# A change to a kernel

A Trainium2 kernel in Tile. Each change is traced through the code before it is run; then its result is given, and at the end why.

## The reference

~~~python
import numpy as np
import jax
import jax.numpy as jnp
def _softmax(x, axis=-1):
    return jax.nn.softmax(x, axis=axis)
def _gelu(x):
    return jax.nn.gelu(x, approximate=True)
def _silu(x):
    return jax.nn.silu(x)
def _sigmoid(x):
    return jax.nn.sigmoid(x)
def _layernorm(x, axis=-1, eps=1e-05):
    m = jnp.mean(x, axis=axis, keepdims=True)
    v = jnp.var(x, axis=axis, keepdims=True)
    return (x - m) / jnp.sqrt(v + eps)
def _scatter_add(tgt, idx, src, axis=0):
    return tgt.at[idx].add(src)
def _segment_sum(src, seg, n):
    return jax.ops.segment_sum(src, seg, n)
kernel_name = 'mk_gnn_preln_d2_gnn_r16_b816f7'
def setup_inputs(seed: int=0):
    np.random.seed(seed)
    _w = jnp.asarray
    def _rec_inputs():
        import jax
        import jax.numpy as jnp
        _gk = jax.random.key(seed)
        x = -0.000202 + 1 * jax.random.normal(jax.random.fold_in(_gk, 1), (6250, 128), jnp.float32)
        _s = jax.random.randint(jax.random.fold_in(_gk, 2), (100000,), 0, 6250, jnp.int32)
        _d = jax.random.randint(jax.random.fold_in(_gk, 3), (100000,), 0, 6250, jnp.int32)
        _loop = jnp.arange(6250, dtype=jnp.int32)
        src = jnp.concatenate([_s, _d, _loop])
        dst = jnp.concatenate([_d, _s, _loop])
        _o = jnp.argsort(dst, stable=True)
        src = src[_o]
        dst = dst[_o]
        return (x, src, dst)
    x, src, dst = _rec_inputs()
    def _L0_gnn_setup():
        import jax, jax.numpy as jnp
        import numpy as np
        N = 3125
        E = 50000
        D = 128
        L = 2
        EPS = 1e-05
        def _layer_norm(y, g, b):
            mu = jnp.mean(y, axis=-1, keepdims=True)
            var = jnp.mean((y - mu) ** 2, axis=-1, keepdims=True)
            return (y - mu) * jax.lax.rsqrt(var + EPS) * g + b
        key = jax.random.key(seed)
        ks = jax.random.split(key, 16)
        x = jax.random.normal(ks[0], (N, D), dtype=jnp.float32)
        edge_index = jax.random.randint(ks[1], (2, E), 0, N, dtype=jnp.int64)
        s = 1.0 / np.sqrt(D)
        s2 = 1.0 / np.sqrt(2 * D)
        return {'x': x, 'edge_index': edge_index, 'W_enc': jax.random.normal(ks[2], (D, D), jnp.float32) * s, 'b_enc': jnp.zeros((D,), jnp.float32), 'msg_W1': jax.random.normal(ks[3], (L, D, 2 * D), jnp.float32) * s2, 'msg_b1': jnp.zeros((L, D), jnp.float32), 'msg_W2': jax.random.normal(ks[4], (L, D, D), jnp.float32) * s, 'msg_b2': jnp.zeros((L, D), jnp.float32), 'upd_W': jax.random.normal(ks[5], (L, D, 2 * D), jnp.float32) * s2, 'upd_b': jnp.zeros((L, D), jnp.float32), 'ln_g': jnp.ones((L, D), jnp.float32), 'ln_b': jnp.zeros((L, D), jnp.float32), 'W_out': jax.random.normal(ks[6], (D, D), jnp.float32) * s, 'b_out': jnp.zeros((D,), jnp.float32)}
    _L0_gnn_all = _L0_gnn_setup()
    _L0_gnn_in = {k: v for k, v in _L0_gnn_all.items() if k in ('W_enc', 'b_enc', 'msg_W1', 'msg_b1', 'msg_W2', 'msg_b2', 'upd_W', 'upd_b', 'ln_g', 'ln_b', 'W_out', 'b_out')}
    del _L0_gnn_all
    def _L1_gnn_setup():
        import jax, jax.numpy as jnp
        import numpy as np
        NUM_LAYERS = 3
        HIDDEN = 128
        N_NODES = 3125
        N_EDGES = 37500
        key = jax.random.key(seed)
        ks = jax.random.split(key, 5)
        x = jax.random.normal(ks[0], (N_NODES, HIDDEN), dtype=jnp.float32)
        edge_index = jax.random.randint(ks[1], (2, N_EDGES), 0, N_NODES, dtype=jnp.int32)
        scale = 1.0 / np.sqrt(HIDDEN)
        Wl = jax.random.uniform(ks[2], (NUM_LAYERS, HIDDEN, HIDDEN), jnp.float32, -scale, scale)
        bl = jnp.zeros((NUM_LAYERS, HIDDEN), dtype=jnp.float32)
        Wr = jax.random.uniform(ks[3], (NUM_LAYERS, HIDDEN, HIDDEN), jnp.float32, -scale, scale)
        return {'x': x, 'edge_index': edge_index, 'Wl': Wl, 'bl': bl, 'Wr': Wr}
    _L1_gnn_all = _L1_gnn_setup()
    _L1_gnn_in = {k: v for k, v in _L1_gnn_all.items() if k in ('Wl', 'bl', 'Wr')}
    del _L1_gnn_all
    return {'x': x, 'src': src, 'dst': dst, 'L0_gnn_W_enc': _L0_gnn_in['W_enc'], 'L0_gnn_b_enc': _L0_gnn_in['b_enc'], 'L0_gnn_msg_W1': _L0_gnn_in['msg_W1'], 'L0_gnn_msg_b1': _L0_gnn_in['msg_b1'], 'L0_gnn_msg_W2': _L0_gnn_in['msg_W2'], 'L0_gnn_msg_b2': _L0_gnn_in['msg_b2'], 'L0_gnn_upd_W': _L0_gnn_in['upd_W'], 'L0_gnn_upd_b': _L0_gnn_in['upd_b'], 'L0_gnn_ln_g': _L0_gnn_in['ln_g'], 'L0_gnn_ln_b': _L0_gnn_in['ln_b'], 'L0_gnn_W_out': _L0_gnn_in['W_out'], 'L0_gnn_b_out': _L0_gnn_in['b_out'], 'L1_gnn_Wl': _L1_gnn_in['Wl'], 'L1_gnn_bl': _L1_gnn_in['bl'], 'L1_gnn_Wr': _L1_gnn_in['Wr']}
def reference(x, src, dst, L0_gnn_W_enc, L0_gnn_b_enc, L0_gnn_msg_W1, L0_gnn_msg_b1, L0_gnn_msg_W2, L0_gnn_msg_b2, L0_gnn_upd_W, L0_gnn_upd_b, L0_gnn_ln_g, L0_gnn_ln_b, L0_gnn_W_out, L0_gnn_b_out, L1_gnn_Wl, L1_gnn_bl, L1_gnn_Wr):
    import jax
    import jax.numpy as jnp
    def _L0_gnn_ref(x, edge_index, W_enc, b_enc, msg_W1, msg_b1, msg_W2, msg_b2, upd_W, upd_b, ln_g, ln_b, W_out, b_out):
        import jax, jax.numpy as jnp
        import numpy as np
        N = 3125
        E = 50000
        D = 128
        L = 2
        EPS = 1e-05
        def _layer_norm(y, g, b):
            mu = jnp.mean(y, axis=-1, keepdims=True)
            var = jnp.mean((y - mu) ** 2, axis=-1, keepdims=True)
            return (y - mu) * jax.lax.rsqrt(var + EPS) * g + b
        h = x @ W_enc.T + b_enc
        row, col = (edge_index[0], edge_index[1])
        n_layers = msg_W1.shape[0]
        for l in range(n_layers):
            m = jnp.concatenate([h[row], h[col]], axis=-1)
            m = jax.nn.relu(m @ msg_W1[l].T + msg_b1[l])
            m = m @ msg_W2[l].T + msg_b2[l]
            agg = jax.ops.segment_sum(m, col, num_segments=h.shape[0])
            upd = jnp.concatenate([h, agg], axis=-1) @ upd_W[l].T + upd_b[l]
            h = _layer_norm(h + upd, ln_g[l], ln_b[l])
        return h @ W_out.T + b_out
    def _L1_gnn_ref(x, edge_index, Wl, bl, Wr):
        import jax, jax.numpy as jnp
        import numpy as np
        NUM_LAYERS = 3
        HIDDEN = 128
        N_NODES = 3125
        N_EDGES = 37500
        src = edge_index[0]
        dst = edge_index[1]
        n = x.shape[0]
        deg = jax.ops.segment_sum(jnp.ones(src.shape[0], dtype=x.dtype), dst, num_segments=n)
        inv_deg = (1.0 / jnp.maximum(deg, 1.0))[:, None]
        h = x
        for i in range(NUM_LAYERS):
            agg = jax.ops.segment_sum(h[src], dst, num_segments=n) * inv_deg
            h = agg @ Wl[i].T + bl[i] + h @ Wr[i].T
            if i < NUM_LAYERS - 1:
                h = jax.nn.relu(h)
        return h
    edge_index = jnp.stack([src, dst])
    h = jnp.maximum(_layernorm(x, axis=-1), 0.0)
    x = x + _L0_gnn_ref(h, edge_index, L0_gnn_W_enc, L0_gnn_b_enc, L0_gnn_msg_W1, L0_gnn_msg_b1, L0_gnn_msg_W2, L0_gnn_msg_b2, L0_gnn_upd_W, L0_gnn_upd_b, L0_gnn_ln_g, L0_gnn_ln_b, L0_gnn_W_out, L0_gnn_b_out)
    h = jnp.maximum(_layernorm(x, axis=-1), 0.0)
    x = x + _L1_gnn_ref(h, edge_index, L1_gnn_Wl, L1_gnn_bl, L1_gnn_Wr)
    return x
_drawn_inputs = setup_inputs
def setup_inputs(seed=0):
    import zlib
    import numpy as np
    out = dict(_drawn_inputs(seed))
    spreads = {'L0_gnn_b_enc': (0.0, 0.1),
     'L0_gnn_msg_b1': (0.0, 0.1),
     'L0_gnn_msg_b2': (0.0, 0.1),
     'L0_gnn_upd_b': (0.0, 0.8),
     'L0_gnn_ln_g': (1.0, 0.2),
     'L0_gnn_ln_b': (0.0, 0.1),
     'L0_gnn_b_out': (0.0, 0.1),
     'L1_gnn_bl': (0.0, 0.1)}
    factors = {}
    for name, (base, spread) in spreads.items():
        noise = np.random.default_rng([zlib.crc32(name.encode()), seed]).standard_normal(out[name].shape)
        drawn = base * np.exp(spread * noise) if base else spread * noise
        out[name] = jnp.asarray(drawn.astype(out[name].dtype))
    for name, factor in factors.items():
        out[name] = (out[name] * factor).astype(out[name].dtype)
    return out
~~~

## The kernel

This version passes the check below.

~~~python
from contextlib import ExitStack
import concourse.bass as bass
import concourse.tile as tile
from concourse import mybir
from concourse._compat import with_exitstack
from concourse.bass import ds
from concourse.masks import make_identity
F32 = mybir.dt.float32
BF16 = mybir.dt.bfloat16
F32R = mybir.dt.float32r
U8 = mybir.dt.uint8
F16 = mybir.dt.float16
I32 = mybir.dt.int32
AF = mybir.ActivationFunctionType
OP = mybir.AluOpType
AX = mybir.AxisListType
PSUM = bass.MemoryType.PSUM
DRAM = bass.MemoryType.DRAM
D = 128
B = 128
C = 36
STEP = 16
G = 13
FAR = 8192
EPS = 1e-5
ENC, OUT = 0, 11
A1, B1, W2, UH, UA = ([1 + 5 * l + k for l in range(2)] for k in range(5))
WL, WR = ([12 + 2 * l + k for l in range(3)] for k in range(2))
W2R = [18, 19]
NW = 20
C_ENC, C_OUT = 0, 9
C_B2, C_UB, C_G, C_B = ([1 + 4 * l + k for l in range(2)] for k in range(4))
C_BL = [10, 11, 12]
NV = 13
R_B1, R_UB, R_OUT, R_BL = [0, 1], [2, 3], 4, [5, 6, 7]
NR = 8
@with_exitstack
def gnn_kernel(ctx: ExitStack, tc: tile.TileContext, x, src, dst, weights, columns, rows, out, edges):
    nc = tc.nc
    dram = ctx.enter_context(tc.tile_pool(name="dram", bufs=1, space=DRAM))
    const = ctx.enter_context(tc.tile_pool(name="const", bufs=1))
    ident = const.tile([D, D], F32, name="ident")
    make_identity(nc, ident)
    miss_i = const.tile([1, 1], I32, name="miss_i")
    fast(tc, dram, ident, miss_i, x, src, dst, weights, columns, rows, out, edges)
    tc.strict_bb_all_engine_barrier()
    missed = nc.values_load(miss_i[0:1, 0:1], min_val=0, max_val=1,
                            skip_runtime_bounds_check_because="a comparison's result")
    with tc.If(missed > 0):
        general(tc, dram, ident, x, src, dst, weights, columns, rows, out)
def fast(tc, dram, ident, miss_i, x, src, dst, weights, columns, rows, out, edges):
    nc = tc.nc
    N = x.shape[0]
    NB = N // B
    NK = NB + 1
    NOUT = out.shape[0]
    EP = dst.shape[1] * 128
    edg = dram.tile([EP, 4], F16, name="edg")
    cnt = dram.tile([NB, B, NB, B], U8, name="cnt")
    svd = dram.tile([NB, NK * 2, B], BF16, name="svd")
    ohd = dram.tile([NB, B, NK * B], BF16, name="ohd")
    x1d = dram.tile([N, D], F32, name="x1d")
    with ExitStack() as ctx:
        keep = ctx.enter_context(tc.tile_pool(name="keep", bufs=1))
        psum = ctx.enter_context(tc.tile_pool(name="psum", bufs=1, space=PSUM))
        def one_hots(to, v):
            n = v.shape[1] // 2
            nc.vector.tensor_tensor(to, v.rearrange("p (r e) -> p r e", e=2).unsqueeze(2).to_broadcast([B, n, B, 2]),
                                    iota_2.unsqueeze(1).to_broadcast([B, n, B, 2]), OP.is_equal)
        def bank(name="mm"):
            return psum.tile([B, 512], F32, name=name, bufs=3 if name == "pe" else 1)
        first = [ENC, A1[0], B1[0], A1[1], B1[1], OUT, WL[0], WR[0], WL[1], WR[1], WL[2], WR[2]]
        at = {k: i for i, k in enumerate(first)}
        wt = keep.tile([D, len(first), D], F32, name="wt")
        col = keep.tile([D, NV], F32, name="col")
        row = keep.tile([B, NR, D], F32, name="row")
        nc.sync.dma_start(col, columns)
        nc.sync.dma_start(row, rows.to_broadcast([B, NR, D]))
        for k, i in at.items():
            nc.sync.dma_start(wt[:, i, :], weights[:, k, :])
        ident_b = keep.tile([B, B], BF16, name="ident_b")
        nc.vector.tensor_copy(ident_b, ident)
        eps = keep.tile([B, 1], F32, name="eps")
        nc.vector.memset(eps, EPS)
        iota_f = keep.tile([B, B], F32, name="iota_f")
        nc.gpsimd.iota(iota_f, pattern=[[1, B]], base=1, channel_multiplier=0, allow_small_or_imprecise_dtypes=True)
        iota = keep.tile([B, B], F16, name="iota")
        nc.vector.tensor_copy(iota, iota_f)
        iota_2 = keep.tile([B, B, 2], F16, name="iota_2")
        nc.vector.tensor_copy(iota_2, iota_f.unsqueeze(2).to_broadcast([B, B, 2]))
        iota_ck = keep.tile([B, C, NB], F16, name="iota_ck")
        nc.vector.tensor_copy(iota_ck, iota_f[:, :NB].unsqueeze(1).to_broadcast([B, C, NB]))
        part = keep.tile([B, 1], F32, name="part")
        nc.gpsimd.iota(part, pattern=[[0, 1]], base=1, channel_multiplier=1, allow_small_or_imprecise_dtypes=True)
        before = keep.tile([B, B], F16, name="before")
        nc.vector.tensor_scalar(before, iota_f, part, None, op0=OP.is_gt)
        upto = keep.tile([B, B], F16, name="upto")
        nc.vector.tensor_scalar(upto, iota_f, part, -1.0, op0=OP.is_ge, op1=OP.mult)
        ones_f = keep.tile([B, B], F32, name="ones_f")
        nc.vector.memset(ones_f, 1.0)
        a3, h2 = [None, None], [None, None]
        right = ExitStack()
        a3[0] = right.enter_context(tc.tile_pool(name="a3_0", bufs=1, side="right")).tile([B, NB, 3, D], BF16, name="a3_0")
        hT = keep.tile([D, N], F32, name="hT")
        deg = keep.tile([B, NB], F32, name="deg")
        inv = keep.tile([B, NB], F32, name="inv")
        start_i = keep.tile([1, NB], I32, name="start_i")
        w2ua = keep.tile([D, 2, D], F32, name="w2ua")
        uh1 = keep.tile([D, 2, D], F32, name="uh1")
        b2ua = keep.tile([B, 2, D], F32, name="b2ua")
        with tc.tile_pool(name="pre", bufs=1) as pre:
            n = dst.shape[1]
            tab = pre.tile([128, n, 4], F16, name="tab")
            for k, e in ((1, dst), (0, src)):
                v = pre.tile([128, n], I32, name="v", bufs=2)
                nc.sync.dma_start(v, e)
                for j, (op, by) in enumerate(((OP.arith_shift_right, 7), (OP.bitwise_and, B - 1))):
                    q = pre.tile([128, n], I32, name="q", bufs=2)
                    nc.vector.tensor_scalar(q, v, by, None, op0=op)
                    nc.scalar.activation(tab[:, :, 2 * j + k], q, AF.Copy, bias=0.0 if (k, j) == (1, 0) else 1.0)
            nc.sync.dma_start(edg.rearrange("(p j) k -> p j k", p=128), tab)
            m = n // STEP
            smp = tab.rearrange("p (m s) k -> p m s k", s=STEP)[:, :, 0, 1]
            less = pre.tile([128, NB, m], F16, name="less")
            wno = pre.tile([128, NB], F16, name="wno")
            nc.vector.tensor_scalar_add(wno, iota_f[:, :NB], -1.0)
            nc.vector.tensor_tensor(less, smp.unsqueeze(1).to_broadcast([128, NB, m]),
                                    wno.unsqueeze(2).to_broadcast([128, NB, m]), OP.is_lt)
            tot = pre.tile([128, NB], F32, name="tot")
            nc.vector.tensor_reduce(tot, less, AX.X, OP.add)
            p = bank()
            nc.tensor.matmul(p[:, :NB], ones_f, tot, start=True, stop=True)
            st = pre.tile([1, NB], F32, name="st")
            nc.vector.tensor_scalar(st, p[0:1, :NB], float(STEP), -float(STEP), op0=OP.mult, op1=OP.add)
            nc.vector.tensor_scalar(st, st, 0.0, float(EP - C * 128), op0=OP.max, op1=OP.min)
            nc.vector.tensor_copy(start_i, st)
            uw = pre.tile([D, 3, 2, D], F32, name="uw")
            for l in range(2):
                for j, k in enumerate((W2R[l], UA[l], UH[l])):
                    nc.sync.dma_start(uw[:, j, l, :], weights[:, k, :])
                p = bank()
                nc.tensor.matmul(p[:, :D], uw[:, 0, l, :], uw[:, 1, l, :], start=True, stop=True)
                b2 = pre.tile([D, B], F32, name="b2")
                nc.vector.tensor_copy(b2, col[:, C_B2[l]:C_B2[l] + 1].to_broadcast([D, B]))
                nc.tensor.matmul(p[:, D:2 * D], b2, uw[:, 1, l, :], start=True, stop=True)
                nc.vector.tensor_copy(w2ua[:, l, :], p[:, :D])
                nc.vector.tensor_copy(b2ua[:, l, :], p[:, D:2 * D])
                nc.vector.tensor_add(uh1[:, l, :], uw[:, 2, l, :], ident)
        work = ctx.enter_context(tc.tile_pool(name="work", bufs=2))
        def split(to, p):
            r = work.tile([B, D], F32, name="rest")
            nc.scalar.copy(to[:, 0], p)
            nc.vector.tensor_tensor(r, p, to[:, 0], OP.subtract)
            nc.vector.tensor_copy(to[:, 1], r)
            nc.vector.tensor_tensor(to[:, 2], r, to[:, 1], OP.subtract)
        def normalized(y):
            s = work.tile([B, 6], F32, name="bn_s")
            nc.vector.bn_stats(s, y)
            a = work.tile([B, 2], F32, name="bn_a")
            nc.vector.bn_aggr(a, s)
            r = work.tile([B, 1], F32, name="bn_r")
            nc.scalar.activation(r, a[:, 1:2], AF.Sqrt, bias=eps)
            nc.vector.reciprocal(r, r)
            z = work.tile([B, D], F32, name="z")
            nc.vector.tensor_scalar(z, y, a[:, 0:1], r, op0=OP.subtract, op1=OP.mult)
            return z
        def nodes(w):
            return slice(w * B, (w + 1) * B)
        def source_rows(w, l, to):
            p = bank()
            nc.tensor.matmul(p[:, :D], hT[:, nodes(w)], wt[:, at[A1[l]], :], start=True, stop=True)
            split(to[:, w], p[:, :D])
        def target_rows(w, l):
            p = bank()
            nc.tensor.matmul(p[:, :D], hT[:, nodes(w)], wt[:, at[B1[l]], :], start=True, stop=True)
            b = work.tile([B, D], F32, name="b")
            nc.vector.tensor_add(b, p[:, :D], row[:, R_B1[l], :])
            t = work.tile([B, 3, D], BF16, name="b3")
            split(t, b)
            return t
        def mean_rows(w, l, u, to):
            nc.scalar.activation(to[:, w, 0, :], u, AF.Relu)
            nc.vector.scalar_tensor_tensor(to[:, w, 1, :], u, 0.0, to[:, w, 0, :].bitcast(F32),
                                           op0=OP.max, op1=OP.subtract)
            p = bank()
            nc.tensor.transpose(p[:, :B], u, ident)
            t = work.tile([D, B], F32, name="uT")
            nc.scalar.activation(t, p[:, :B], AF.Relu)
            yield
            q = bank()
            nc.tensor.matmul(q[:, :D], t, wt[:, at[WR[l]], :], start=True, stop=True)
            nc.vector.tensor_add(hT[:, nodes(w)], q[:, :D], row[:, R_BL[l], :])
            yield
        with tc.tile_pool(name="enc", bufs=2) as enc:
            for g in range(0, NB, 4):
                k = min(4, NB - g)
                xr = enc.tile([B, 4, D], F32, name="xr")
                nc.sync.dma_start(xr[:, :k, :], x[g * B:(g + k) * B, :].rearrange("(k p) f -> p k f", p=B))
                pz = bank("pe")
                for j in range(k):
                    nc.tensor.transpose(pz[:, j * B:(j + 1) * B], normalized(xr[:, j, :]), ident)
                zT = enc.tile([D, 4 * B], F32, name="zT")
                nc.scalar.activation(zT[:, :k * B], pz[:, :k * B], AF.Relu)
                ph = bank("pe")
                nc.tensor.matmul(ph[:, :k * B], wt[:, at[ENC], :], zT[:, :k * B], start=True, stop=True)
                nc.scalar.activation(hT[:, g * B:(g + k) * B], ph[:, :k * B], AF.Identity, bias=col[:, C_ENC:C_ENC + 1])
                for j in range(k):
                    source_rows(g + j, 0, a3[0])
        stage = ExitStack()
        both = stage.enter_context(tc.tile_pool(name="both", bufs=2))
        a3[1] = both.tile([B, NB, 3, D], BF16, name="a3_1", bufs=1)
        part_of = ExitStack()
        early = part_of.enter_context(tc.tile_pool(name="early", bufs=2))
        sv = {}
        def sort(w):
            first_edge = nc.values_load(start_i[0:1, w:w + 1], engines=[mybir.EngineType.SP], min_val=0,
                                        max_val=EP - C * 128, skip_runtime_bounds_check_because="clamped when computed")
            ed = early.tile([128, C, 4], F16, name="ed", bufs=3)
            nc.sync.dma_start(ed, edg[ds(first_edge, C * 128), :].rearrange("(p c) k -> p c k", c=C))
            yield
            key = early.tile([128, C], F16, name="key")
            nc.vector.scalar_tensor_tensor(key, ed[:, :, 1], float(w), ed[:, :, 0], op0=OP.is_equal, op1=OP.mult)
            H, Q = C // 2, C // 4
            oh = early.tile([128, C, NB], F16, name="oh", bufs=1)
            nc.vector.tensor_tensor(oh, key.unsqueeze(2).to_broadcast([128, C, NB]), iota_ck, OP.is_equal)
            yield
            half = early.tile([128, H, NB], F16, name="half", bufs=1)
            nc.vector.tensor_add(half, oh[:, :H], oh[:, H:])
            four = early.tile([128, 2, NB, Q + 1], F16, name="four", bufs=1)
            nc.vector.tensor_add(four[:, 0, :, 1:], half[:, :Q].rearrange("p c k -> p k c"), half[:, Q:].rearrange("p c k -> p k c"))
            tot = early.tile([128, NB], F16, name="tot")
            with nc.allow_low_precision("small integers"):
                nc.vector.tensor_reduce(tot, four[:, 0, :, 1:], AX.X, OP.add)
            yield
            pi = bank("so")
            nc.tensor.matmul(pi[:, :NB], before, tot, start=True, stop=False)
            nc.tensor.matmul(pi[:, 1:NB], upto, tot[:, :NB - 1], start=False, stop=True)
            nc.scalar.copy(four[:, 0, :, 0], pi[:, :NB])
            yield
            num, last = (four[:, x].rearrange("p k c -> p (k c)") for x in range(2))
            nc.vector.tensor_tensor_scan(last, num, num, 0.0, OP.add, OP.bypass)
            last = four[:, 1, :, 1:].rearrange("p k c -> p c k")
            upper = early.tile([128, H, NB], F16, name="upper", bufs=1)
            nc.scalar.copy(upper[:, Q:], last)
            nc.vector.tensor_sub(upper[:, :Q], last, half[:, Q:])
            yield
            run = early.tile([128, C, NB], F16, name="run", bufs=1)
            nc.vector.tensor_sub(run[:, :H], upper, oh[:, H:])
            nc.vector.tensor_mul(run[:, :H], run[:, :H], oh[:, :H])
            nc.vector.tensor_mul(run[:, H:], upper, oh[:, H:])
            yield
            rank = early.tile([128, C], F32, name="rank")
            nc.vector.tensor_reduce(rank, run, AX.X, OP.add)
            yield
            fit = early.tile([128, C], F16, name="fit")
            nc.vector.tensor_scalar(fit, rank, float(B), None, op0=OP.is_le)
            own = early.tile([128, C], F16, name="own")
            nc.vector.tensor_scalar(own, key, float(w + 1), None, op0=OP.is_equal)
            over = early.tile([128, C], F16, name="over")
            nc.vector.scalar_tensor_tensor(over, rank, float(B), own, op0=OP.is_gt, op1=OP.mult)
            place = early.tile([128, C], F16, name="place")
            nc.vector.scalar_tensor_tensor(place, over, 1.0 - B, rank, op0=OP.mult, op1=OP.add)
            yield
            pair = ed.bitcast(F32)[:, :, 1]
            v = early.tile([128, C, NK], F32, name="v", bufs=1)
            lo = early.tile([128, C], F32, name="lo")
            nc.vector.tensor_mul(lo, fit, pair)
            nc.vector.tensor_mul(v[:, :, NB], over, pair)
            nc.vector.tensor_tensor(v[:, :, :NB], oh, lo.unsqueeze(2).to_broadcast([128, C, NB]), OP.mult)
            halves = v.bitcast(F16)
            yield
            ps = bank("so")
            Q = 6
            picks = []
            for c in range(0, C, Q):
                picks.append(early.tile([128, Q // 2, B, 2], F16, name="pick", bufs=C // Q))
                one_hots(picks[-1], place[:, c:c + Q])
                if c % (2 * Q):
                    yield
            for c in range(C):
                nc.tensor.matmul(ps[:, :2 * NK], picks[c // Q][:, c % Q // 2, :, c % 2], halves[:, c, :],
                                 start=(c == 0), stop=(c == C - 1))
                if c % 12 == 11:
                    yield
            s = early.tile([B, 2, NK], F16, name="sv", bufs=3)
            nc.scalar.copy(s.rearrange("p k b -> p b k"), ps[:, :2 * NK].rearrange("p (b k) -> p b k", k=2))
            r = early.tile([B, 2 * NK], BF16, name="sv_b")
            nc.scalar.copy(r, ps[:, :2 * NK])
            yield
            pt = psum.tile([2 * NK, B], BF16, name="pt")
            nc.tensor.transpose(pt, r, ident_b)
            t = early.tile([2 * NK, B], BF16, name="sv_t")
            nc.scalar.copy(t, pt)
            nc.sync.dma_start(svd[w], t)
            sv[w] = s
            yield
        m_ring = [both.tile([B, 4, D + 1], F32, name=f"m{k}", bufs=1) for k in range(3)]
        for t in m_ring:
            nc.vector.memset(t[:, :, D:], 1.0)
        batches = [list(range(g, min(g + 4, NB))) for g in range(0, NB, 4)]
        batches[-1].append(NB)
        turn = [0]
        spread = {}
        def fetch(l, w, i):
            cols = batches[i]
            n, c0 = len(cols), cols[0]
            v = both.tile([B, 8, B], BF16, name="v_all", bufs=4)
            nc.sync.dma_start(v[:, :2 * n], svd[w:w + 1, 2 * c0:2 * (c0 + n), :].to_broadcast([B, 2 * n, B]))
            h = None
            if l == 1:
                h = late.tile([B, 4 * B], BF16, name="hd_b", bufs=4)
                nc.sync.dma_start(h[:, :n * B], ohd[w, :, c0 * B:(c0 + n) * B])
            spread[l, w, i] = v, h
        def node_hot(l, w, i):
            v, h = spread.pop((l, w, i))
            n = len(batches[i])
            t = both.tile([B, 4, 2, B], BF16, name="ot", bufs=4)
            nc.vector.tensor_scalar(t[:, :n].rearrange("p j k s -> p (j k) s"), v[:, :2 * n], part, None, op0=OP.is_equal)
            return t, h
        def hot_first(w, i):
            cols = batches[i]
            s, n, c0 = sv[w], len(cols), cols[0]
            hot = early.tile([B, 2, 2, B, 2], BF16, name="hot", bufs=3)
            for k in range(2):
                one_hots(hot[:, k, :n // 2], s[:, k, c0:c0 + n])
            t, _ = node_hot(0, w, i)
            hd = early.tile([B, 4, B], F32, name="hd", bufs=3)
            nc.scalar.copy(hd[:, :n].rearrange("p (r e) v -> p r e v", e=2), hot[:, 1, :n // 2].rearrange("p r v e -> p r e v"))
            nc.sync.dma_start(ohd[w, :, c0 * B:(c0 + n) * B], hot[:, 1, :n // 2].rearrange("p r v e -> p (r v e)"))
            return t, hd, hot
        def counts(w, i, hot, kept):
            cols = batches[i]
            n, c0 = len(cols), cols[0]
            pa = bank("pa")
            for j in range(n):
                nc.tensor.matmul(pa[:, j * B:(j + 1) * B], hot[:, 0, j // 2, :, j % 2], hot[:, 1, j // 2, :, j % 2], start=True, stop=True)
            ca = early.tile([B, 4, B], U8, name="ca", bufs=3)
            nc.scalar.copy(ca[:, :n], pa[:, :n * B].rearrange("p (j d) -> p j d", d=B))
            o = w - c0
            if 0 <= o < 4:
                kept.append(early.tile([B, B], F32, name="kept"))
                nc.scalar.copy(kept[0], pa[:, o * B:(o + 1) * B])
            blocks = min(n, NB - c0)
            for lo, hi in ((0, o), (o + 1, blocks)) if 0 <= o < 4 else ((0, blocks),):
                if lo < hi:
                    nc.sync.dma_start(cnt[w, :, c0 + lo:c0 + hi, :], ca[:, lo:hi])
            if cols[-1] == NB:
                c2 = early.tile([B, B], U8, name="c2")
                nc.vector.tensor_add(c2, kept[0], pa[:, (n - 1) * B:n * B])
                nc.sync.dma_start(cnt[w, :, w, :], c2)
        def hot_again(w, i):
            t, h = node_hot(1, w, i)
            n = len(batches[i])
            hd = late.tile([B, 4, B], F32R, name="hd_r", bufs=4)
            nc.scalar.copy(hd[:, :n].rearrange("p (r e) v -> p r e v", e=2),
                           h[:, :n * B].rearrange("p (r v e) -> p r e v", v=B, e=2))
            return t, hd, None
        def picked(w, l, cols, t, b3):
            n = len(cols)
            pe = bank("pe")
            for j, c in enumerate(cols):
                o = slice(j * D, (j + 1) * D)
                block = w if c == NB else c
                for k in range(3):
                    nc.tensor.matmul(pe[:, o], t[:, j, 0, :], a3[l][:, block, k, :], start=(k == 0), stop=False)
                for k in range(3):
                    nc.tensor.matmul(pe[:, o], t[:, j, 1, :], b3[:, k, :], start=False, stop=(k == 2))
            pe = pe[:, :n * D].rearrange("p (j f) -> p j f", f=D)
            if l == 0:
                m = m_ring[turn[0] % 3]
                turn[0] += 1
                nc.scalar.activation(m[:, :n, :D], pe, AF.Relu)
                return m
            m = late.tile([B, 4, 2, D], F32R, name="m_r", bufs=4)
            nc.scalar.activation(m[:, :n, 0, :], pe, AF.Relu)
            nc.vector.scalar_tensor_tensor(m[:, :n, 1, :], pe, 0.0, m[:, :n, 0, :].bitcast(F32),
                                           op0=OP.max, op1=OP.subtract)
            return m
        def summed(l, cols, m, hd, agg):
            F = 2 * D if l else D + 1
            for j, c in enumerate(cols):
                v = m[:, j].rearrange("p k f -> p (k f)") if l else m[:, j, :]
                nc.tensor.matmul(agg[:, :F], hd[:, j, :], v, start=(c == 0), stop=(c == NB))
        def update(w, l, agg):
            if l == 0:
                nc.vector.tensor_copy(deg[:, w:w + 1], agg[:, D:D + 1])
            else:
                xw = work.tile([B, D], F32, name="xw")
                nc.sync.dma_start(xw, x[nodes(w), :])
            s = work.tile([B, D], F32, name="agg_s")
            nc.scalar.copy(s, agg[:, :D])
            if l == 1:
                nc.vector.tensor_add(s, s, agg[:, D:2 * D])
            yield
            p = bank()
            nc.tensor.transpose(p[:, :B], s, ident)
            sT = work.tile([D, B], F32, name="agg_t")
            nc.scalar.copy(sT, p[:, :B])
            yield
            p = bank()
            nc.tensor.matmul(p[:, :D], sT, w2ua[:, l, :], start=True, stop=False)
            nc.tensor.matmul(p[:, :D], hT[:, nodes(w)], uh1[:, l, :], start=False, stop=True)
            y = work.tile([B, D], F32, name="y")
            nc.vector.scalar_tensor_tensor(y, b2ua[:, l, :], deg[:, w:w + 1], row[:, R_UB[l], :], op0=OP.mult, op1=OP.add)
            nc.vector.tensor_add(y, y, p[:, :D])
            z = normalized(y)
            yield
            p = bank()
            nc.tensor.transpose(p[:, :B], z, ident)
            nc.vector.tensor_scalar(hT[:, nodes(w)], p[:, :B], col[:, C_G[l]:C_G[l] + 1], col[:, C_B[l]:C_B[l] + 1],
                                    op0=OP.mult, op1=OP.add)
            yield
            if l == 0:
                source_rows(w, 1, a3[1])
                yield
                return
            p = bank()
            nc.tensor.matmul(p[:, :D], hT[:, nodes(w)], wt[:, at[OUT], :], start=True, stop=True)
            nc.vector.tensor_add(xw, xw, row[:, R_OUT, :])
            nc.vector.tensor_add(xw, xw, p[:, :D])
            nc.sync.dma_start(x1d[nodes(w), :], xw)
            z = normalized(xw)
            yield
            yield from mean_rows(w, 0, z, h2[0])
        behind = iter(())
        pending = []
        def settle(most):
            nonlocal behind
            while len(pending) > most:
                w, l, cols, m, hd, agg = pending.pop(0)
                if not agg:
                    agg.append(bank("agg"))
                summed(l, cols, m, hd, agg[0])
                if cols[-1] == NB:
                    for _ in behind:
                        pass
                    behind = update(w, l, agg[0])
                    next(behind)
        ahead = (None for w in range(NB) for _ in sort(w))
        while 0 not in sv:
            next(ahead)
        b3 = target_rows(0, 0)
        NI = len(batches)
        for l in range(2):
            if l == 1:
                part_of.close()
                right.close()
                h2[0] = ctx.enter_context(tc.tile_pool(name="h2_0", bufs=1, side="right")).tile(
                    [B, NB, 2, D], F32R, name="h2_0")
                late = part_of.enter_context(tc.tile_pool(name="late", bufs=2))
            def fetch_at(q):
                if q < NB * NI:
                    fetch(l, q // NI, q % NI)
            def hot_at(q):
                w, i = divmod(q, NI)
                if w == NB:
                    return None
                return hot_again(w, i) if l else hot_first(w, i)
            for q in range(3):
                fetch_at(q)
            hot = hot_at(0)
            for w in range(NB):
                agg, kept = [], []
                for i, cols in enumerate(batches):
                    q = w * NI + i
                    fetch_at(q + 3)
                    t, hd, h = hot
                    hot = hot_at(q + 1)
                    m = picked(w, l, cols, t, b3)
                    pending.append((w, l, cols, m, hd, agg))
                    settle(1 + l)
                    if l == 0:
                        counts(w, i, h, kept)
                    if i > l and (l or i % 2):
                        next(behind, None)
                    for _ in range(2 if i % 3 == 2 else 1):
                        next(ahead, None)
                    while i == NI - 4 and l == 0 and w + 1 < NB and w + 1 not in sv:
                        next(ahead)
                    if i == NI - 6 and (l, w) != (1, NB - 1):
                        b3_next = target_rows((w + 1) % NB, l + (w + 1) // NB)
                b3 = b3_next
        settle(0)
        nc.vector.tensor_scalar_max(inv, deg, 1.0)
        nc.vector.reciprocal(inv, inv)
        found = work.tile([B, 1], F32, name="found")
        nc.vector.tensor_reduce(found, deg, AX.X, OP.add)
        p = bank("so")
        nc.tensor.matmul(p[:, 0:1], ones_f, found, start=True, stop=True)
        nc.vector.tensor_scalar(found[0:1, :], p[0:1, 0:1], float(edges), None, op0=OP.not_equal)
        nc.vector.tensor_copy(miss_i, found[0:1, :])
        part_of.close()
        stage.close()
        h2[1] = ctx.enter_context(tc.tile_pool(name="h2_1", bufs=1, side="right")).tile([B, NB, 2, D], F32R, name="h2_1")
        mats = ctx.enter_context(tc.tile_pool(name="mats", bufs=3))
        R, K = 8, 4
        def averaged(l, g, n, p):
            s = work.tile([D, 4 * B], F32, name="sums")
            nc.scalar.copy(s[:, :n * B], p[:, :n * B])
            yield
            for j in range(n):
                w = g + j
                q = bank("pa")
                nc.tensor.matmul(q[:, :D], s[:, j * B:(j + 1) * B], wt[:, at[WL[l]], :], start=True, stop=True)
                u = work.tile([B, D], F32, name="u")
                nc.vector.scalar_tensor_tensor(u, q[:, :D], inv[:, w:w + 1], hT[:, nodes(w)], op0=OP.mult, op1=OP.add)
                if l < 2:
                    yield
                    yield from mean_rows(w, l + 1, u, h2[(l + 1) % 2])
                    continue
                xw = work.tile([B, D], F32, name="xw")
                nc.sync.dma_start(xw, x1d[nodes(w), :])
                nc.vector.tensor_add(u, u, xw)
                m = min(B, NOUT - w * B)
                nc.sync.dma_start(out[w * B:w * B + m, :], u[:m, :])
                yield
        turn = 0
        for l in range(3):
            for g in range(0, NB, 4):
                n = min(4, NB - g)
                p = bank("pe")
                for s in range(NB):
                    if s % R == 0:
                        r = min(R, NB - s)
                        c8 = mats.tile([B, 4, R, B], U8, name="c8")
                        nc.sync.dma_start(c8[:, :n, :r], cnt[g:g + n, :, s:s + r, :].rearrange("w p s d -> p w s d"))
                    if s % K == 0:
                        k = min(K, NB - s)
                        cf = mats.tile([B, K, 4, B], F32R, name="cf")
                        (nc.scalar.copy if turn % 2 else nc.vector.tensor_copy)(
                            cf[:, :k, :n].rearrange("p s w d -> p w s d"), c8[:, :n, s % R:s % R + k])
                        turn += 1
                    if s % 3 == 2:
                        next(behind, None)
                    for k in range(2):
                        nc.tensor.matmul(p[:, :n * B], h2[l % 2][:, s, k, :],
                                         cf[:, s % K, :n].rearrange("p w d -> p (w d)"),
                                         start=(s == 0 and k == 0), stop=(s == NB - 1 and k == 1))
                for _ in behind:
                    pass
                behind = averaged(l, g, n, p)
                next(behind, None)
        for _ in behind:
            pass
def general(tc, dram, ident, x, src, dst, weights, columns, rows, out):
    nc = tc.nc
    N = x.shape[0]
    NOUT = out.shape[0]
    NB = N // B
    NG = dst.shape[1] // G
    BC = 4
    FC = BC * B
    steps = [(b, min(BC, NB - b)) for b in range(0, NB, BC)]
    ctx = ExitStack()
    const = ctx.enter_context(tc.tile_pool(name="g_const", bufs=1))
    src_i = const.tile([B, NG * G], I32, name="src_i")
    dst_i = const.tile([B, NG * G], I32, name="dst_i")
    wt = const.tile([D, NW, D], F32, name="g_wt")
    col = const.tile([D, NV], F32, name="g_col")
    b1_row = const.tile([B, 2, D], F32, name="b1_row")
    nc.sync.dma_start(dst_i, dst)
    nc.sync.dma_start(src_i, src)
    nc.sync.dma_start(wt, weights)
    nc.sync.dma_start(col, columns)
    nc.sync.dma_start(b1_row, rows[:, R_B1[0]:R_B1[1] + 1, :].to_broadcast([B, 2, D]))
    mean_w = const.tile([D, D], F32, name="mean_w")
    nc.vector.memset(mean_w, 1.0 / D)
    ones = const.tile([B, D], F32, name="ones")
    nc.vector.memset(ones, 1.0)
    eps = const.tile([D, 1], F32, name="g_eps")
    nc.vector.memset(eps, EPS)
    iota = const.tile([B, FC], F32, name="g_iota")
    nc.gpsimd.iota(iota, pattern=[[1, FC]], base=0, channel_multiplier=0, allow_small_or_imprecise_dtypes=True)
    xT = const.tile([D, N], F32, name="g_xT")
    hT = const.tile([D, N], F32, name="g_hT")
    aggT = const.tile([D, N], F32, name="g_aggT")
    deg = const.tile([D, N], F32, name="g_deg")
    nc.vector.memset(deg, 0.0)
    tab_s = dram.tile([N, D], F32, name="tab_s")
    tab_d = dram.tile([N, D], F32, name="tab_d")
    def mm(psum, pairs, n):
        p = psum.tile([D, FC], F32, name="mm", bufs=4)
        for k, (w, r) in enumerate(pairs):
            nc.tensor.matmul(p[:, :n], w, r, start=(k == 0), stop=(k == len(pairs) - 1))
        return p[:, :n]
    def normalized(work, psum, y, n):
        d = work.tile([D, FC], F32, name="ln_d")
        s = work.tile([D, FC], F32, name="ln_s")
        nc.vector.tensor_sub(d[:, :n], y, mm(psum, [(mean_w, y)], n))
        nc.scalar.activation(s[:, :n], d[:, :n], AF.Square)
        v = mm(psum, [(mean_w, s[:, :n])], n)
        r = work.tile([D, FC], F32, name="ln_r")
        nc.scalar.activation(r[:, :n], v, AF.Sqrt, bias=eps)
        nc.vector.reciprocal(r[:, :n], r[:, :n])
        nc.vector.tensor_mul(d[:, :n], d[:, :n], r[:, :n])
        return d[:, :n]
    def table_rows(work, psum, b, nb, w0, nt, bias=None):
        p = psum.tile([B, BC, nt * D], F32, name="rows", bufs=2)
        r = work.tile([B, BC, nt * D], F32, name="rows_s")
        for k in range(nb):
            nc.tensor.matmul(p[:, k, :], hT[:, (b + k) * B:(b + k + 1) * B],
                             wt[:, w0:w0 + nt, :].rearrange("p t o -> p (t o)"), start=True, stop=True)
        nc.scalar.copy(r[:, :nb, :D], p[:, :nb, :D])
        nc.sync.dma_start(tab_s[b * B:(b + nb) * B, :].rearrange("(k p) f -> p k f", p=B), r[:, :nb, :D])
        if nt == 2:
            nc.vector.tensor_tensor(r[:, :nb, D:], p[:, :nb, D:],
                                    b1_row[:, bias:bias + 1, :].to_broadcast([B, nb, D]), OP.add)
            nc.sync.dma_start(tab_d[b * B:(b + nb) * B, :].rearrange("(k p) f -> p k f", p=B), r[:, :nb, D:])
    def dense(body):
        with tc.tile_pool(name="dense", bufs=2) as work, tc.tile_pool(name="dense_p", bufs=1, space=PSUM) as psum:
            for b, nb in steps:
                body(work, psum, b, nb, slice(b * B, (b + nb) * B), nb * B)
    def encode(work, psum, b, nb, c, n):
        xr = work.tile([B, BC, D], F32, name="g_xr")
        nc.sync.dma_start(xr[:, :nb, :], x[c, :].rearrange("(k p) f -> p k f", p=B))
        p = psum.tile([D, FC], F32, name="mm", bufs=4)
        for k in range(nb):
            nc.tensor.transpose(p[:, k * B:(k + 1) * B], xr[:, k, :], ident)
        nc.scalar.copy(xT[:, c], p[:, :n])
        z = normalized(work, psum, xT[:, c], n)
        nc.scalar.activation(z, z, AF.Relu)
        nc.vector.tensor_scalar(hT[:, c], mm(psum, [(wt[:, ENC, :], z)], n),
                                col[:, C_ENC:C_ENC + 1], None, op0=OP.add)
        table_rows(work, psum, b, nb, A1[0], 2, 0)
    def update(l):
        def body(work, psum, b, nb, c, n):
            t = work.tile([D, FC], F32, name="t")
            y = work.tile([D, FC], F32, name="g_y")
            nc.vector.scalar_tensor_tensor(t[:, :n], deg[:, c], col[:, C_B2[l]:C_B2[l] + 1],
                                           mm(psum, [(wt[:, W2[l], :], aggT[:, c])], n),
                                           op0=OP.mult, op1=OP.add)
            u = mm(psum, [(wt[:, UH[l], :], hT[:, c]), (wt[:, UA[l], :], t[:, :n])], n)
            nc.vector.scalar_tensor_tensor(y[:, :n], u, col[:, C_UB[l]:C_UB[l] + 1], hT[:, c],
                                           op0=OP.add, op1=OP.add)
            z = normalized(work, psum, y[:, :n], n)
            nc.vector.tensor_scalar(hT[:, c], z, col[:, C_G[l]:C_G[l] + 1], col[:, C_B[l]:C_B[l] + 1],
                                    op0=OP.mult, op1=OP.add)
            if l == 0:
                table_rows(work, psum, b, nb, A1[1], 2, 1)
                return
            nc.vector.scalar_tensor_tensor(xT[:, c], mm(psum, [(wt[:, OUT, :], hT[:, c])], n),
                                           col[:, C_OUT:C_OUT + 1], xT[:, c], op0=OP.add, op1=OP.add)
            z = normalized(work, psum, xT[:, c], n)
            nc.scalar.activation(hT[:, c], z, AF.Relu)
            table_rows(work, psum, b, nb, WL[0], 1)
            nc.vector.tensor_scalar_max(deg[:, c], deg[:, c], 1.0)
            nc.vector.reciprocal(deg[:, c], deg[:, c])
        return body
    def average(l):
        def body(work, psum, b, nb, c, n):
            u = work.tile([D, FC], F32, name="g_u")
            nc.vector.tensor_mul(u[:, :n], aggT[:, c], deg[:, c])
            p = mm(psum, [(wt[:, WR[l], :], hT[:, c])], n)
            nc.vector.scalar_tensor_tensor(u[:, :n], p, col[:, C_BL[l]:C_BL[l] + 1], u[:, :n],
                                           op0=OP.add, op1=OP.add)
            if l < 2:
                nc.scalar.activation(hT[:, c], u[:, :n], AF.Relu)
                table_rows(work, psum, b, nb, WL[l + 1], 1)
                return
            nc.vector.tensor_add(u[:, :n], u[:, :n], xT[:, c])
            p = psum.tile([B, BC, D], F32, name="rows", bufs=2)
            r = work.tile([B, BC, D], F32, name="rows_s")
            for k in range(nb):
                nc.tensor.transpose(p[:, k, :], u[:, k * B:(k + 1) * B], ident)
            nc.scalar.copy(r[:, :nb, :], p[:, :nb, :])
            for k in range(nb):
                m = min(B, NOUT - (b + k) * B)
                nc.sync.dma_start(out[(b + k) * B:(b + k) * B + m, :], r[:m, k, :])
        return body
    def gather(to, table, idx, j):
        nc.gpsimd.indirect_dma_start(out=to[:, j * D:(j + 1) * D], out_offset=None, in_=table[:, :],
                                     in_offset=bass.IndirectOffsetOnAxis(ap=idx, axis=0))
    def sums(with_targets, count=False):
        nc.vector.memset(aggT, 0.0)
        with tc.tile_pool(name="any", bufs=2) as work, tc.tile_pool(name="any_p", bufs=2, space=PSUM) as psum:
            with tc.For_i(0, NG, 1) as g:
                si = work.tile([B, G], I32, name="si")
                nc.vector.tensor_copy(si, src_i[:, ds(g * G, G)])
                di = work.tile([B, G], I32, name="di")
                nc.vector.tensor_copy(di, dst_i[:, ds(g * G, G)])
                m = work.tile([B, G * D], F32, name="m", bufs=1)
                for j in range(G):
                    gather(m, tab_s, si[:, j:j + 1], j)
                if with_targets:
                    t = work.tile([B, G * D], F32, name="t", bufs=1)
                    ci = work.tile([B, G], I32, name="ci")
                    nc.vector.tensor_scalar_min(ci, di, float(N - 1))
                    for j in range(G):
                        gather(t, tab_d, ci[:, j:j + 1], j)
                    nc.vector.tensor_add(m, m, t)
                    nc.scalar.activation(m, m, AF.Relu)
                df = work.tile([B, G], F32, name="df")
                nc.vector.tensor_copy(df, di)
                for b, nb in steps:
                    n, c = nb * B, slice(b * B, (b + nb) * B)
                    off = work.tile([B, G], F32, name="off")
                    nc.vector.tensor_scalar_add(off, df, float(-b * B))
                    ps = psum.tile([D, FC], F32, name="ps")
                    pd = psum.tile([D, FC], F32, name="pd") if count else None
                    for j in range(G):
                        hot = work.tile([B, FC], F32, name="g_hot", bufs=4)
                        nc.vector.tensor_scalar(hot[:, :n], iota[:, :n], off[:, j:j + 1], None, op0=OP.is_equal)
                        first, last = j == 0, j == G - 1
                        nc.tensor.matmul(ps[:, :n], m[:, j * D:(j + 1) * D], hot[:, :n], start=first, stop=last)
                        if count:
                            nc.tensor.matmul(pd[:, :n], ones, hot[:, :n], start=first, stop=last)
                    nc.vector.tensor_add(aggT[:, c], aggT[:, c], ps[:, :n])
                    if count:
                        nc.vector.tensor_add(deg[:, c], deg[:, c], pd[:, :n])
    with ctx:
        dense(encode)
        for l in range(2):
            sums(True, count=(l == 0))
            dense(update(l))
        for l in range(3):
            sums(False)
            dense(average(l))
def kernel(x, src, dst, L0_gnn_W_enc, L0_gnn_b_enc, L0_gnn_msg_W1, L0_gnn_msg_b1, L0_gnn_msg_W2, L0_gnn_msg_b2,
           L0_gnn_upd_W, L0_gnn_upd_b, L0_gnn_ln_g, L0_gnn_ln_b, L0_gnn_W_out, L0_gnn_b_out,
           L1_gnn_Wl, L1_gnn_bl, L1_gnn_Wr):
    import numpy as np
    import concourse.bacc as bacc
    from concourse.bass_utils import run_bass_kernel_spmd
    def padded(e, fill):
        e = np.asarray(e)
        return np.concatenate([e, np.full(-len(e) % (128 * STEP * G), fill, e.dtype)]).reshape(128, -1)
    x = np.asarray(x)
    w1, uw = np.asarray(L0_gnn_msg_W1), np.asarray(L0_gnn_upd_W)
    weights, columns = [L0_gnn_W_enc], [L0_gnn_b_enc]
    for l in range(2):
        weights += [w1[l, :, :D], w1[l, :, D:], L0_gnn_msg_W2[l], uw[l, :, :D], uw[l, :, D:]]
        columns += [L0_gnn_msg_b2[l], L0_gnn_upd_b[l], L0_gnn_ln_g[l], L0_gnn_ln_b[l]]
    weights.append(L0_gnn_W_out)
    columns.append(L0_gnn_b_out)
    for l in range(3):
        weights += [L1_gnn_Wl[l], L1_gnn_Wr[l]]
        columns.append(L1_gnn_bl[l])
    weights += [np.asarray(L0_gnn_msg_W2[l]).T for l in range(2)]
    rows = [L0_gnn_msg_b1[0], L0_gnn_msg_b1[1], L0_gnn_upd_b[0], L0_gnn_upd_b[1], L0_gnn_b_out, *L1_gnn_bl]
    arrays = {
        "x": np.concatenate([x, np.zeros((-len(x) % B, D), x.dtype)]),
        "src": padded(src, 0),
        "dst": padded(dst, FAR),
        "weights": np.ascontiguousarray(np.stack([np.asarray(w) for w in weights]).transpose(2, 0, 1)),
        "columns": np.ascontiguousarray(np.stack([np.asarray(c) for c in columns]).transpose(1, 0)),
        "rows": np.stack([np.asarray(r) for r in rows])[None],
    }
    nc = bacc.Bacc("TRN2", target_bir_lowering=False, num_devices=1)
    args = [nc.dram_tensor(f"in_{k}", a.shape, mybir.dt.from_np(a.dtype), kind="ExternalInput").ap()
            for k, a in arrays.items()]
    out = nc.dram_tensor("out", x.shape, F32, kind="ExternalOutput").ap()
    with tile.TileContext(nc) as tc:
        gnn_kernel(tc, *args, out, len(np.asarray(src)))
    r = run_bass_kernel_spmd(nc, [{f"in_{k}": a for k, a in arrays.items()}], core_ids=[0])
    return r.results[0]["out"]
~~~

## The check

Each version is built for the chip and then run in the instruction-level simulator with its race detector on. The run must end, and the outputs must be finite and agree with the reference within bounds. A version can fail by a data race, a semaphore race, a deadlock, NaN or inf, wrong values, a read of memory that it has not written, or a refusal by the build. The simulator fills memory that was never written with NaN and refuses most reads of bytes that still belong to an earlier tile. Tile gives a tile its slot at its first write; tiles of one tag take their slots in the order in which the code first writes them, while other ready work may be reordered; a deadlock over slots is found when the kernel is built. The race detector takes semaphore waits and drains, with what follows from them, as order. Queue order serves between TensorE's matmuls and transposes, except in the row-tile case below; on another engine it does not order a compute instruction's write after an earlier compute instruction's read, whatever the distance. It also counts as data races, when nothing orders them, two engines on one PSUM bank and 32-partition quadrant, reads included; two matmuls from different row tiles of one tiling mode into one bank and quadrant; and two Pool instructions in which different Q7 cores both read or both write the same 16 partitions, the cores being counted from each operand's start partition. A wait on an engine's compute instruction covers its earlier compute instructions. Most reads of SBUF or PSUM bytes last written under another tensor's name are refused, padding included.

## Change 1, to the kernel above

~~~diff
--- before.py
+++ after.py
@@ -68,7 +68,7 @@
             nc.vector.tensor_tensor(to, v.rearrange("p (r e) -> p r e", e=2).unsqueeze(2).to_broadcast([B, n, B, 2]),
                                     iota_2.unsqueeze(1).to_broadcast([B, n, B, 2]), OP.is_equal)
         def bank(name="mm"):
-            return psum.tile([B, 512], F32, name=name, bufs=3 if name == "pe" else 1)
+            return psum.tile([B, 512], F32, name=name, bufs={"pe": 3, "mm": 2}.get(name, 1))
         first = [ENC, A1[0], B1[0], A1[1], B1[1], OUT, WL[0], WR[0], WL[1], WR[1], WL[2], WR[2]]
         at = {k: i for i, k in enumerate(first)}
         wt = keep.tile([D, len(first), D], F32, name="wt")
@@ -78,8 +78,6 @@
         nc.sync.dma_start(row, rows.to_broadcast([B, NR, D]))
         for k, i in at.items():
             nc.sync.dma_start(wt[:, i, :], weights[:, k, :])
-        ident_b = keep.tile([B, B], BF16, name="ident_b")
-        nc.vector.tensor_copy(ident_b, ident)
         eps = keep.tile([B, 1], F32, name="eps")
         nc.vector.memset(eps, EPS)
         iota_f = keep.tile([B, B], F32, name="iota_f")
@@ -284,13 +282,13 @@
                     yield
             s = early.tile([B, 2, NK], F16, name="sv", bufs=3)
             nc.scalar.copy(s.rearrange("p k b -> p b k"), ps[:, :2 * NK].rearrange("p (b k) -> p b k", k=2))
-            r = early.tile([B, 2 * NK], BF16, name="sv_b")
+            r = early.tile([B, 2 * NK], F32, name="sv_f")
             nc.scalar.copy(r, ps[:, :2 * NK])
             yield
-            pt = psum.tile([2 * NK, B], BF16, name="pt")
-            nc.tensor.transpose(pt, r, ident_b)
+            pt = bank()
+            nc.tensor.transpose(pt[:2 * NK, :B], r, ident)
             t = early.tile([2 * NK, B], BF16, name="sv_t")
-            nc.scalar.copy(t, pt)
+            nc.scalar.copy(t, pt[:2 * NK, :B])
             nc.sync.dma_start(svd[w], t)
             sv[w] = s
             yield
@@ -324,7 +322,7 @@
             for k in range(2):
                 one_hots(hot[:, k, :n // 2], s[:, k, c0:c0 + n])
             t, _ = node_hot(0, w, i)
-            hd = early.tile([B, 4, B], F32, name="hd", bufs=3)
+            hd = early.tile([B, 4, B], F32, name="hd", bufs=4)
             nc.scalar.copy(hd[:, :n].rearrange("p (r e) v -> p r e v", e=2), hot[:, 1, :n // 2].rearrange("p r v e -> p r e v"))
             nc.sync.dma_start(ohd[w, :, c0 * B:(c0 + n) * B], hot[:, 1, :n // 2].rearrange("p r v e -> p (r v e)"))
             return t, hd, hot
@@ -453,19 +451,20 @@
                     fetch(l, q // NI, q % NI)
             def hot_at(q):
                 w, i = divmod(q, NI)
-                if w == NB:
+                if w >= NB:
                     return None
                 return hot_again(w, i) if l else hot_first(w, i)
-            for q in range(3):
+            A = 2 - l
+            for q in range(A + 2):
                 fetch_at(q)
-            hot = hot_at(0)
+            hots = [hot_at(q) for q in range(A)]
             for w in range(NB):
                 agg, kept = [], []
                 for i, cols in enumerate(batches):
                     q = w * NI + i
-                    fetch_at(q + 3)
-                    t, hd, h = hot
-                    hot = hot_at(q + 1)
+                    fetch_at(q + A + 2)
+                    hots.append(hot_at(q + A))
+                    t, hd, h = hots.pop(0)
                     m = picked(w, l, cols, t, b3)
                     pending.append((w, l, cols, m, hd, agg))
                     settle(1 + l)
@@ -475,7 +474,7 @@
                         next(behind, None)
                     for _ in range(2 if i % 3 == 2 else 1):
                         next(ahead, None)
-                    while i == NI - 4 and l == 0 and w + 1 < NB and w + 1 not in sv:
+                    while i == NI - 5 and l == 0 and w + 1 < NB and w + 1 not in sv:
                         next(ahead)
                     if i == NI - 6 and (l, w) != (1, NB - 1):
                         b3_next = target_rows((w + 1) % NB, l + (w + 1) // NB)
~~~

### Trace

1. Hunks in order.
   - `bank` gives tag "mm" two buffers.
   - `ident_b` (keep pool, 256 bytes) goes.
   - In `sort`, `r` becomes F32 `sv_f`. The "pt" PSUM tag is replaced by a "mm" bank, sliced `[:2 * NK, :B]`, and the transpose uses `ident`.
   - `hd` goes from 3 to 4 buffers.
   - The main loop gets a lookahead `A = 2 - l`: a list `hots`, fetch distance A + 2, hot distance A, and guard `w >= NB`.
   - The forced drain of `ahead` moves from i == NI - 5 + 1 to i == NI - 5.

2. Sizes: 6250 rows pad to N = 6272, so NB = 49 and NK = 50. `batches` has 13 entries, the last being [48, 49], so NI = 13.

3. PSUM. Before: mm 1, pe 3, so 1, pt 1, pa 1, agg 1 = 8 banks. After: mm 2, pe 3, so 1, pa 1, agg 1 = 8. The Trainium skill's page on PSUM gives 8 banks per partition, so the pool fits exactly.

4. SBUF in layer 0, where `early` is open, bytes per partition with padding to 32.
   - const: 544.
   - keep without `ident_b`: wt 6144, col 64, row 4096, eps 32, iota_f 512, iota 256, iota_2 512, iota_ck 3552, part 32, before and upto 512, ones_f 512, hT 25088, deg, inv and start_i 672, w2ua, uh1 and b2ua 3072. Sum 45056.
   - a3_0 on the right: 49·3·128·2 = 37632.
   - work: 7552 per set, doubled to 15104 (counting tags of all stages).
   - both: a3_1 37632, ring 3·2080 = 6240, v_all 8192, ot 8192. Sum 60256.
   - early: ed 864, key 192, oh 3552, half 1792, four 1984, tot 256, upper 1792, run 3552, rank 320, fit/own/over/place 768, v 7200, lo 320, pick 9216, sv 672, sv_f 2·416 = 832, sv_t 512, hot 6144, hd 4·2048 = 8192, ca 1536, kept 1024, c2 256. Sum 50976.
   - Total: 544 + 45056 + 37632 + 15104 + 60256 + 50976 = 209568. The skill's SBUF page leaves about 208 KiB = 212992. Some 3.4 KB remain, so the space fits. Layer 1 swaps in h2_0 (50176) and late (28672) and reaches 199808.

5. Is the new transpose legal? `r` is [128, 100] F32 in SBUF, `ident` is [128, 128] F32, and the output is F32 in PSUM at partitions 0..99, columns 0..127, which is 512 bytes of one bank. The dtypes agree and M = 100 is within 128. `nc.scalar.copy(t, pt[:2 * NK, :B])` reads exactly the bytes written. `r` is fully written by `nc.scalar.copy(r, ps[:, :2 * NK])`. The values are integers up to 128, so the bf16 `t` stays exact. `ident` is made before `fast` is called. No other line of `fast` names `ident_b`.

6. Could the shared "mm" tag trap `sort` against another generator? That needs an mm tile kept across a yield. In `sort` the bank, transpose and copy stand together with no yield. In `update` each `p` is consumed before its yield: the copy to sT, the add to y, the scale into hT, the add to xw. `mean_rows` reads `p` before its first yield and `q` before its second. `source_rows` and `target_rows` do not yield. Every mm tile therefore has its last reader traced before the next tile is requested, and even one slot would do.

7. Fetch slots, layer 0, A = 2. The prologue fetches q = 0..3, filling the 4 `v_all` slots; `hot_at(0)` and `hot_at(1)` then read v0 and v1. Trip q = 0 fetches v4 over v0, already read, then `hot_at(2)` reads v2. A middle trip q fetches v(q+4) over v(q), read at trip q-2. The last trips hit `if q < NB * NI` (637) and fetch nothing. `spread.pop` finds its key, since q+2 was fetched two trips earlier.

8. Does a fetch read `svd[w + 1]` before it is written? Distance 4 enters the next w when i + 4 = 13, at i = 9. The drain `while i == NI - 5` runs at the end of trip i = 8 until `w + 1` is in `sv`, and `nc.sync.dma_start(svd[w], t)` is traced before `sv[w] = s`. The write comes one trip ahead of the read, and Tile orders the pair by its dependency on the DRAM tile. `hot_first(w + 1, 0)` is called at i = 11, also later.

9. Does the drain upset the `sv` ring of 3? `sort` has 17 yields, and a w advances it 13 + 4 = 17 steps. At w = 0, i = 8, 12 steps are done and 5 are forced. The five steps left in that w start the next sort, which then finishes just at i = 8 of the following w. Live tiles are sv[w] and sv[w+1]; sv[w+2] is written only during w + 1, when sv[w] has been left. Three slots cover it.

10. The `hot` ring of 3. At trip q, `hot_at(q + 2)` takes the slot of hot(q-1). Its readers are the ohd DMA and the hd copy in `hot_first`, and `counts` of trip q-1. All are traced before, so hot holds q, q+1, q+2.

11. The `hd` ring of 4. `settle(1)` leaves one entry pending, so when hd(q+2) is first written, hd(q-1) is still owed to `summed`. The live set is q-1, q, q+1, q+2, exactly four. hd(q-2) was summed at trip q-1. With three buffers this would have been a cycle; the raise to 4 matches the lookahead. For `ot` (4 slots) the live set is q, q+1, q+2, since `picked` consumes it at once.

12. The end of layer 0: q + 2 reaches 637 and 638, `divmod` gives w = 49 for both, and `w >= NB` returns None. The list is rebuilt for l = 1. There A = 1 gives fetches 0..2, then q + 3, and `hot_at(q + 1)` before the pop, which is the old order call for call.

13. The pool switch. After layer 0 one entry stays pending, its `hd` in `early`, and is summed in trip 1 of layer 1, since `settle(2)` first pops at three entries. In layer 1 only picked q = 0 and 1 are traced on PE before it. Those need `ot` and "pe" banks, three of them, the third being the old m's, already drained into the ring. Nothing on PE ahead of that sum waits for a `late` tile, so reuse of the early region cannot close a circle. The pending count at the boundary is the same one, not two, because `settle(1)` leaves one entry after each trip of layer 0.

14. Weighing: the riskiest new access is the distance-4 read of `svd[w + 1]` at i = 9, closed by the drain at `i == NI - 5`; next is the exactly filled `hd` ring, closed by `bufs=4`. The SBUF margin is 3.4 KB, enough on the bytes added up. No fault was found, so the forecast is that the version passes.

Verdict before the run: it passes the check (chance of passing: 91 in 100).

### Result

The version passed the check.

## Why change 1 passed

A near version produced NaN or inf:

~~~text
NonfiniteError: svd_68 has 131072 nan elements, 100%
~~~

From that version to this one:

~~~diff
--- before.py
+++ after.py
@@ -475,5 +475,5 @@
                     for _ in range(2 if i % 3 == 2 else 1):
                         next(ahead, None)
-                    while i == NI - 4 and l == 0 and w + 1 < NB and w + 1 not in sv:
+                    while i == NI - 5 and l == 0 and w + 1 < NB and w + 1 not in sv:
                         next(ahead)
                     if i == NI - 6 and (l, w) != (1, NB - 1):
~~~

The riskiest access is the longer `svd` lookahead. In layer 0 `A` is 2, so `fetch_at(q + A + 2)` runs four batches ahead. With `NI` = 13 it first asks for `svd[w + 1]` at the start of trip i = 9. The last stage of `sort(w + 1)` writes that row block with `nc.sync.dma_start(svd[w], t)`, just before `sv[w] = s`.

`sort` takes 17 steps. During w = 0 the trips up to i = 8 supply 9 + 3 = 12, so `while i == NI - 5 ...` forces the other 5 at the end of trip 8, ahead of the fetch. The steps of trips 9 to 12 (1 + 1 + 2 + 1 = 5) plus the next 12 then finish each later sort at trip 8 as well.

The near version drained at `NI - 4`, the end of trip 9, after that trip's fetch had been traced. Tile can order a read only behind writes already traced, so the fetch took unwritten DRAM. Its message fits: 131072 = 128·8·128 elements, the whole broadcast read of one four-column batch, all NaN. The rule comes from code order plus the simulator's NaN fill.

On a chip. No chip run of this version is shown, and a pass in the simulator leaves that open.

The trace in hindsight. The forecast was right. Step 8 decided it: it placed the read at i = 9 and the write at the end of i = 8, and the near run confirms that one trip later fails. Step 9's 17 yields, 12 done and 5 forced, recount correctly, as do the 209568 bytes of step 4 and the 199808 of layer 1.

Step 11 is false in "With three buffers this would have been a cycle": `hd(q+2)` would wait for the sum of q-1, which needs only `hd(q-1)`, `m(q-1)` and the agg bank, none of them behind `hd(q+2)`. A three-buffer version was not run. The pass settles the doubts over PSUM and SBUF space, the slot rings and the pool switch at build and in the simulator.

To carry over. When a prefetch distance into a DRAM tile grows, find the first trip whose fetch crosses into the next block and check that the producer's write is traced before that trip's fetch, counting the generator's steps for the first block and a later one.
